# Pacing of the background QKV projection inside the attention loop (the `fill` / `target` schedule)

A Trainium2 kernel in raw Bass, reviewed for correctness before it was run.

## The reference

~~~python
import numpy as np
import jax
import jax.numpy as jnp
def _softmax(x, axis=-1):
    return jax.nn.softmax(x, axis=axis)
def _gelu(x):
    return jax.nn.gelu(x, approximate=True)
def _silu(x):
    return jax.nn.silu(x)
def _sigmoid(x):
    return jax.nn.sigmoid(x)
def _layernorm(x, axis=-1, eps=1e-05):
    m = jnp.mean(x, axis=axis, keepdims=True)
    v = jnp.var(x, axis=axis, keepdims=True)
    return (x - m) / jnp.sqrt(v + eps)
def _scatter_add(tgt, idx, src, axis=0):
    return tgt.at[idx].add(src)
def _segment_sum(src, seg, n):
    return jax.ops.segment_sum(src, seg, n)
kernel_name = 'mk_seq_preln_d1_jaxref_r4_43890f'
def setup_inputs(seed: int=0):
    np.random.seed(seed)
    _w = jnp.asarray
    def _L0_attn_setup():
        import jax, jax.numpy as jnp
        import numpy as np
        HEADS = 32
        key = jax.random.key(seed)
        ks = jax.random.split(key, 5)
        H = 1024
        B, S = (2, 512)
        w_scale = 1.0 / np.sqrt(H)
        return {'x': jax.random.normal(ks[0], (B, S, H), dtype=jnp.float32), 'attn_qkvw': jax.random.normal(ks[1], (H, 3 * H), dtype=jnp.float32) * w_scale, 'attn_qkvb': jax.random.normal(ks[2], (3 * H,), dtype=jnp.float32) * 0.02, 'attn_ow': jax.random.normal(ks[3], (H, H), dtype=jnp.float32) * w_scale, 'attn_ob': jax.random.normal(ks[4], (H,), dtype=jnp.float32) * 0.02}
    _L0_attn_in = _L0_attn_setup()
    def _L0_ffn_setup():
        import jax, jax.numpy as jnp
        import numpy as np
        D = 1024
        F = 2752
        B, S = (4, 512)
        key = jax.random.key(seed)
        k_x, k_g, k_u, k_d = jax.random.split(key, 4)
        scale = 0.02
        return {'x': jax.random.normal(k_x, (B, S, D), dtype=jnp.float32), 'W_gate': jax.random.normal(k_g, (F, D), dtype=jnp.float32) * scale, 'W_up': jax.random.normal(k_u, (F, D), dtype=jnp.float32) * scale, 'W_down': jax.random.normal(k_d, (D, F), dtype=jnp.float32) * scale}
    _L0_ffn_in = _L0_ffn_setup()
    _d = {'L0_attn_x': _L0_attn_in['x'], 'L0_attn_attn_qkvw': _L0_attn_in['attn_qkvw'], 'L0_attn_attn_qkvb': _L0_attn_in['attn_qkvb'], 'L0_attn_attn_ow': _L0_attn_in['attn_ow'], 'L0_attn_attn_ob': _L0_attn_in['attn_ob'], 'L0_ffn_W_gate': _L0_ffn_in['W_gate'], 'L0_ffn_W_up': _L0_ffn_in['W_up'], 'L0_ffn_W_down': _L0_ffn_in['W_down']}
    _x0 = _d['L0_attn_x']
    _d['L0_attn_x'] = jax.random.normal(jax.random.fold_in(jax.random.key(seed), 1), (2, 1024, 1024), dtype=_x0.dtype)
    del _x0
    return _d
def reference(L0_attn_x, L0_attn_attn_qkvw, L0_attn_attn_qkvb, L0_attn_attn_ow, L0_attn_attn_ob, L0_ffn_W_gate, L0_ffn_W_up, L0_ffn_W_down):
    def _L0_attn_ref(x, attn_qkvw, attn_qkvb, attn_ow, attn_ob):
        import jax, jax.numpy as jnp
        import numpy as np
        HEADS = 32
        B, S, H = x.shape
        hd = H // HEADS
        scale = 1.0 / np.sqrt(hd)
        qkv = x @ attn_qkvw + attn_qkvb
        qkv = qkv.reshape(B, S, 3, HEADS, hd)
        q = jnp.transpose(qkv[:, :, 0], (0, 2, 1, 3))
        k = jnp.transpose(qkv[:, :, 1], (0, 2, 1, 3))
        v = jnp.transpose(qkv[:, :, 2], (0, 2, 1, 3))
        scores = jnp.einsum('bhqd,bhkd->bhqk', q, k) * scale
        probs = jax.nn.softmax(scores, axis=-1)
        ctx = jnp.einsum('bhqk,bhkd->bhqd', probs, v)
        ctx = jnp.transpose(ctx, (0, 2, 1, 3)).reshape(B, S, H)
        return ctx @ attn_ow + attn_ob
    def _L0_ffn_ref(x, W_gate, W_up, W_down):
        import jax, jax.numpy as jnp
        import numpy as np
        D = 1024
        F = 2752
        B, S = (4, 512)
        out_shape = x.shape[:-1] + (W_down.shape[0],)
        xt = x.reshape(-1, x.shape[-1])
        up = xt @ W_up.T
        gate = jax.nn.silu(xt @ W_gate.T)
        y = gate * up @ W_down.T
        return y.reshape(out_shape)
    x = L0_attn_x
    x = x + _L0_attn_ref(_layernorm(x, axis=-1), L0_attn_attn_qkvw, L0_attn_attn_qkvb, L0_attn_attn_ow, L0_attn_attn_ob)
    x = x + _L0_ffn_ref(_layernorm(x, axis=-1), L0_ffn_W_gate, L0_ffn_W_up, L0_ffn_W_down)
    return x
_drawn_inputs = setup_inputs
def setup_inputs(seed=0):
    import zlib
    import numpy as np
    out = dict(_drawn_inputs(seed))
    spreads = {}
    factors = {'L0_attn_attn_qkvb': 2.756, 'L0_attn_attn_ob': 2.815}
    for name, (base, spread) in spreads.items():
        noise = np.random.default_rng([zlib.crc32(name.encode()), seed]).standard_normal(out[name].shape)
        drawn = base * np.exp(spread * noise) if base else spread * noise
        out[name] = jnp.asarray(drawn.astype(out[name].dtype))
    for name, factor in factors.items():
        out[name] = (out[name] * factor).astype(out[name].dtype)
    return out
~~~

## The kernel before

This version produced NaN or inf:

~~~text
NonfiniteError: k_d has 49152 nan elements, 50%
~~~

~~~python
import concourse.bass as bass
from concourse import mybir
from contextlib import ExitStack
B, S, H, HEADS, HD, F = 2, 1024, 1024, 32, 32, 2752
P = 128
KT = H // P
TT = S // P
NF = (F + P - 1) // P
FL = F - (NF - 1) * P
GH = 8
NG = HEADS // GH
VW = 66
NPU = 3
LAG = 2
AHEAD = 11
EPS = 1e-5
SCALE = HD ** -0.5
def program(nc, x, wqkv, bqk, bv, wo, bo, wg, wu, wd, ident, out):
    f32, f32r = mybir.dt.float32, mybir.dt.float32r
    ALU, ACT, AX = mybir.AluOpType, mybir.ActivationFunctionType, mybir.AxisListType
    queues = {"pe": [], "act": [], "dve": [], "pool": [], "sp": []}
    ctx = ExitStack()
    class Sem:
        def __init__(self, name):
            self.sem, self.n = ctx.enter_context(nc.semaphore(name)), 0
    sems = {}
    def sem(name):
        if name not in sems:
            sems[name] = Sem(name)
        return sems[name]
    def do(eng, fn, s=None, by=1):
        if s is None:
            queues[eng].append(fn)
            return None
        c = sem(s)
        queues[eng].append(lambda e: fn(e).then_inc(c.sem, by))
        c.n += by
        return (s, c.n)
    waited = {}
    def wait(eng, *values):
        for v in values:
            if v is None or waited.get((eng, v[0]), 0) >= v[1]:
                continue
            waited[eng, v[0]] = v[1]
            c, n = sems[v[0]].sem, v[1]
            queues[eng].append(lambda e, c=c, n=n: e.wait_ge(c, n))
    def dma(dst, src, s, eng="sp"):
        dst, src = (a.bitcast(f32) if a.dtype == f32r else a for a in (dst, src))
        return do(eng, lambda e: e.dma_start(dst, src), s, 16)
    def phase():
        for eng in queues:
            wait(eng, *[(k, c.n) for k, c in sems.items() if c.n])
    class Phase:
        def __init__(self):
            self.stack = ExitStack()
        def sb(self, name, shape, dt=f32):
            return self.stack.enter_context(nc.sbuf_tensor(name, shape, dt))
    with ctx:
        ps = [ctx.enter_context(nc.psum_tensor(f"ps{i}", [P, 512], f32)) for i in range(8)]
        keep = Phase()
        ctx.enter_context(keep.stack)
        idt = keep.sb("idt", [P, P])
        bqk_c = keep.sb("bqk_c", [P, 2 * KT])
        bv_b = keep.sb("bv_b", [P, H])
        bo_b = keep.sb("bo_b", [P, H])
        mv = keep.sb("mv", [P, TT, 2])
        st6 = keep.sb("st6", [P, TT, 12])
        rs = keep.sb("rs", [P, 5, TT])
        xh = keep.sb("xh", [P, KT, S], f32r)
        xl = keep.sb("xl", [P, KT, S], f32r)
        lnp = Phase()
        with lnp.stack:
            ln_x = lnp.sb("ln_x", [P, TT, H])
            ln_n = lnp.sb("ln_n", [P, 2, H])
        atp = Phase()
        with atp.stack:
            wh = atp.sb("wh", [P, 2, KT, 256], f32r)
            wl = atp.sb("wl", [P, 2, KT, 256], f32r)
            wraw = atp.sb("wraw", [P, KT, 256])
            qst = [atp.sb(f"qst{i}", [98, S], f32r) for i in range(3)]
            kst = [atp.sb(f"kst{i}", [98, S], f32r) for i in range(3)]
            stg = [atp.sb(f"stg{i}", [P, 2, 512], f32r) for i in range(2)]
            vt = [atp.sb(f"vt{i}", [P, TT, GH, VW], f32r) for i in range(2)]
            vtmp = atp.sb("vtmp", [P, 256])
            pu = [atp.sb(f"pu{i}", [P, 512]) for i in range(NPU)]
            ph = [atp.sb(f"ph{i}", [P, 512], f32r) for i in range(NPU)]
            pl = [atp.sb(f"pl{i}", [P, 512], f32r) for i in range(NPU)]
            uu = [atp.sb(f"uu{i}", [65, S]) for i in range(2)]
            mx = atp.sb("mx", [P, 2, TT, 2])
            mm = atp.sb("mm", [P, 2, TT])
            mh = atp.sb("mh", [TT, 2, P], f32r)
            ml = atp.sb("ml", [TT, 2, P], f32r)
        tail = Phase()
        with tail.stack:
            y = tail.sb("y", [P, TT, H])
            opp = Phase()
            with opp.stack:
                oraw = opp.sb("oraw", [P, KT, 256])
                oh = opp.sb("oh", [P, KT, H], f32r)
                ol = opp.sb("ol", [P, KT, H], f32r)
                ca = [opp.sb(f"ca{i}", [P, S]) for i in range(2)]
                cb = [opp.sb(f"cb{i}", [P, S]) for i in range(2)]
                cr = [opp.sb(f"cr{i}", [P, S]) for i in range(2)]
                zt = opp.sb("zt", [P, 256])
            l2p = Phase()
            with l2p.stack:
                l2_n = l2p.sb("l2_n", [P, 2, H])
            ffp = Phase()
            with ffp.stack:
                graw = [ffp.sb(f"graw{i}", [P, KT, P]) for i in range(2)]
                draw = ffp.sb("draw", [P, H])
                gh = [ffp.sb(f"gh{i}", [P, KT, P], f32r) for i in range(3)]
                gl = [ffp.sb(f"gl{i}", [P, KT, P], f32r) for i in range(3)]
                dh = [ffp.sb(f"dh{i}", [P, H], f32r) for i in range(3)]
                dl = [ffp.sb(f"dl{i}", [P, H], f32r) for i in range(3)]
                hh = [ffp.sb(f"hh{i}", [P, S], f32r) for i in range(4)]
                hl = [ffp.sb(f"hl{i}", [P, S], f32r) for i in range(4)]
                sg = [ffp.sb(f"sg{i}", [P, 512]) for i in range(2)]
                hf = [ffp.sb(f"hf{i}", [P, 512]) for i in range(2)]
        q_d = nc.dram_tensor("q_d", (B, HEADS, 96, S), f32, kind="Internal").ap()
        k_d = nc.dram_tensor("k_d", (B, HEADS, 96, S), f32, kind="Internal").ap()
        c_d = nc.dram_tensor("c_d", (B, 2, H, S), f32, kind="Internal").ap()
        z_d = nc.dram_tensor("z_d", (B, HEADS, S), f32, kind="Internal").ap()
        r_d = nc.dram_tensor("r_d", (B, HEADS, S), f32, kind="Internal").ap()
        dma(idt[:, :], ident, "d_const")
        dma(bqk_c[:, :], bqk, "d_const")
        dma(bv_b[:, :], bv.partition_broadcast(P), "d_const")
        const = dma(bo_b[:, :], bo.partition_broadcast(P), "d_const")
        def mm3(dst, ah, al, bh, bl, n, i, tag=None):
            for j, (l, r) in enumerate(((ah, bh), (al, bh), (ah, bl))):
                last = i == n - 1 and j == 2
                t = do("pe", lambda e, l=l, r=r, j=j, last=last: e.matmul(dst, l, r, start=(i == 0 and j == 0), stop=last),
                       tag if last else None)
            return t
        def layernorm(src, loaded, nbuf, bank0):
            for t in range(TT):
                wait("dve", loaded[t])
                for j in range(2):
                    a = do("dve", lambda e, t=t, j=j: e.bn_stats(st6[:, t, 6 * j:6 * j + 6], src[:, t, 512 * j:512 * j + 512]), "v_st")
            wait("dve", a)
            for t in range(TT):
                a = do("dve", lambda e, t=t: e.bn_aggr(mv[:, t, :], st6[:, t, :]), "v_st")
            wait("dve", a)
            v, s, r, u = rs[:, 0, :], rs[:, 1, :], rs[:, 2, :], rs[:, 3, :]
            a = do("dve", lambda e: e.tensor_scalar(v, mv[:, :, 1], EPS, None, ALU.add), "v_var")
            wait("act", a)
            b = do("act", lambda e: e.activation(s, v, ACT.Sqrt), "a_sd")
            wait("dve", b)
            c = do("dve", lambda e: e.reciprocal(r, s), "v_st")
            for k in range(1):
                wait("dve", c)
                c = do("dve", lambda e: e.tensor_tensor(u, r, r, ALU.mult), "v_st")
                wait("dve", c)
                c = do("dve", lambda e: e.tensor_tensor(u, u, v, ALU.mult), "v_st")
                wait("dve", c)
                c = do("dve", lambda e: e.tensor_scalar(u, u, -0.5, 1.5, ALU.mult, ALU.add), "v_st")
                wait("dve", c)
                c = do("dve", lambda e: e.tensor_tensor(rs[:, 4, :], r, u, ALU.mult), "v_st")
            wait("dve", c)
            tr = [None] * TT
            ev = [None] * (2 * TT)
            for t in range(TT):
                wait("dve", tr[t - 2] if t >= 2 else None)
                n = do("dve", lambda e, t=t: e.tensor_scalar(nbuf[:, t % 2, :], src[:, t, :], mv[:, t, 0:1], rs[:, 4, t:t + 1],
                                                             ALU.subtract, ALU.mult), "v_n")
                wait("pe", n, const)
                for g in range(2):
                    i = 2 * t + g
                    bk = ps[bank0 + i % 4]
                    wait("pe", ev[i - 4] if i >= 4 else None)
                    for k in range(4):
                        tr[t] = do("pe", lambda e, t=t, k=k, g=g, bk=bk: e.transpose(
                            bk[:, P * k:P * k + P], nbuf[:, t % 2, P * (4 * g + k):P * (4 * g + k) + P], idt[:, :]),
                            "p_tr" if k == 3 else None)
                    wait("act", tr[t])
                    pv = bk[:, :].rearrange("p (k c) -> p k c", k=4)
                    oh_, ol_ = (z[:, 4 * g:4 * g + 4, P * t:P * t + P] for z in (xh, xl))
                    a = do("act", lambda e, o=oh_, pv=pv: e.activation(o, pv, ACT.Copy), "a_xh")
                    wait("dve", a)
                    ev[i] = do("dve", lambda e, o=ol_, o2=oh_, pv=pv: e.tensor_tensor(o, pv, o2, ALU.subtract), "v_xl")
            return ev[-1]
        def attention(b):
            units = [(g, what) for g in range(NG) for what in (2, 0, 1)]
            w_ready, w_done = {}, {}
            raw_free = [None]
            def load_unit(i):
                g, what = units[i]
                slot = i % 2
                wait("sp", raw_free[0])
                d = dma(wraw[:, :, :], wqkv[what, g], "d_w")
                wait("pool", d, w_done.get(i - 2))
                a = do("pool", lambda e: e.tensor_scalar(wh[:, slot], wraw[:, :, :], 1.0, 0.0, ALU.mult, ALU.add), "g_wh")
                wait("dve", a, w_done.get(i - 2))
                raw_free[0] = w_ready[i] = do("dve", lambda e: e.tensor_tensor(wl[:, slot], wraw[:, :, :], wh[:, slot], ALU.subtract), "v_wl")
            nload = [0]
            def loaded(i):
                while nload[0] <= min(i, len(units) - 1):
                    load_unit(nload[0])
                    nload[0] += 1
            bank_free = [None]
            stg_free, nstg = [None, None], [0]
            qk_ready = {}
            v_ready = {}
            v_free = {}
            bgb = ps[6]
            def v_group(g):
                i = 3 * g
                loaded(i + 1)
                vv = vt[g % 2]
                wait("pe", w_ready[i])
                for t in range(TT):
                    wait("pe", bank_free[0])
                    for k in range(KT):
                        z = slice(P * t, P * t + P)
                        a = mm3(bgb[:, 0:256], xh[:, k, z], xl[:, k, z], wh[:, i % 2, k, :], wl[:, i % 2, k, :], KT, k, "p_v")
                        yield 1.5
                    wait("dve", a, v_free.get(g - 2))
                    wait("act", v_free.get(g - 2))
                    wait("dve", sem_last("v_vl"), sem_last("a_vh"))
                    c = do("dve", lambda e, g=g: e.tensor_tensor(vtmp[:, :], bgb[:, 0:256], bv_b[:, 256 * g:256 * g + 256], ALU.add), "v_v")
                    bank_free[0] = c
                    wait("act", c)
                    src = vtmp[:, :].rearrange("p (h d) -> p h d", d=HD)
                    hi, lo = vv[:, t, :, 0:HD], vv[:, t, :, HD:2 * HD]
                    c = do("act", lambda e, hi=hi, src=src: e.activation(hi, src, ACT.Copy), "a_vh")
                    wait("dve", c)
                    v_ready[g] = do("dve", lambda e, hi=hi, lo=lo, src=src: e.tensor_tensor(lo, src, hi, ALU.subtract), "v_vl")
                w_done[i] = a
            def sem_last(name):
                c = sems.get(name)
                return (name, c.n) if c and c.n else None
            def qk_chunk(c, what):
                i = 3 * (c // 2) + 1 + what
                loaded(i + (c % 2))
                wait("pe", w_ready[i])
                cols = slice(P * (c % 2), P * (c % 2) + P)
                for half in range(2):
                    z = slice(512 * half, 512 * half + 512)
                    wait("pe", bank_free[0])
                    for k in range(KT):
                        a = mm3(bgb[:, :], wh[:, i % 2, k, cols], wl[:, i % 2, k, cols], xh[:, k, z], xl[:, k, z], KT, k, "p_qk")
                        yield 3
                    sl = nstg[0] % 2
                    nstg[0] += 1
                    bias = bqk_c[:, KT * what + c:KT * what + c + 1]
                    wait("act", a, stg_free[sl], const)
                    d = do("act", lambda e, sl=sl, bias=bias: e.activation(stg[sl][:, 0, :], bgb[:, :], ACT.Identity, bias=bias), "a_qh")
                    wait("dve", d, stg_free[sl])
                    bank_free[0] = d = do("dve", lambda e, sl=sl, bias=bias: e.scalar_tensor_tensor(
                        stg[sl][:, 1, :], bgb[:, :], bias, stg[sl][:, 0, :], ALU.add, ALU.subtract), "v_ql")
                    wait("sp", d)
                    hs = slice(4 * c, 4 * c + 4)
                    dst, three = (q_d, (0, 0, 1)) if what == 0 else (k_d, (0, 1, 0))
                    for r, part in enumerate(three):
                        for h in range(4 * c, 4 * c + 4):
                            o = HD * (h - 4 * c)
                            d = dma(dst[b, h, HD * r:HD * r + HD, z], stg[sl][o:o + HD, part, :], f"d_stg{sl}")
                    stg_free[sl] = d
                    qk_ready.setdefault(c, []).append(d)
                if c % 2:
                    w_done[i] = a
            def background():
                for c in range(1, KT):
                    if c % 2 == 0:
                        yield from v_group(c // 2)
                    yield from qk_chunk(c, 0)
                    yield from qk_chunk(c, 1)
            st_done, stack_ready, m_ready = {}, {}, {}
            st_free, a_free, pv_free = [None] * 2, [None] * 2, [None] * 2
            p_free = [None] * NPU
            u_free = [None] * 2
            seen = {"a": 0, "st": 0}
            ones = []
            for i in range(3):
                ones.append(do("dve", lambda e, i=i: e.memset(kst[i][96:98, :].bitcast(f32), -1.0), "v_one"))
            for i in range(2):
                ones.append(do("dve", lambda e, i=i: e.memset(vt[i][:, :, :, 64:65].bitcast(f32), 1.0), "v_one"))
            def load_stack(j):
                if j >= HEADS:
                    return
                wait("sp", *qk_ready[j // 4], st_done.get(j - 3))
                dma(qst[j % 3][0:96, :], q_d[b, j], f"d_st{j % 3}")
                stack_ready[j] = dma(kst[j % 3][0:96, :], k_d[b, j], f"d_st{j % 3}")
            def scores(j, t, half):
                wait("pe", stack_ready[j])
                if True:
                    n = seen["a"] % 2
                    seen["a"] += 1
                    bk = ps[2 + n]
                    wait("pe", a_free[n])
                    a = do("pe", lambda e, half=half, bk=bk: e.matmul(
                        bk[:, :], qst[j % 3][0:96, P * t:P * t + P], kst[j % 3][0:96, 512 * half:512 * half + 512],
                        start=True, stop=True), "p_a")
                    wait("dve", a)
                    a_free[n] = do("dve", lambda e, half=half, bk=bk: e.reduce_max(mx[:, j % 2, t, half:half + 1], bk[:, :], AX.X), "v_mx")
                if t == TT - 1 and half == 1:
                    wait("dve", a_free[0], a_free[1])
                    a = do("dve", lambda e: e.reduce_max(mm[:, j % 2, :], mx[:, j % 2, :, :], AX.X), "v_mm")
                    wait("pe", a, bank7[0])
                    a = do("pe", lambda e: e.transpose(ps[7][0:TT, 0:P], mm[:, j % 2, :], idt[:, :]), "p_m")
                    wait("dve", a, m_ready.get(j - 2))
                    c = do("dve", lambda e: e.tensor_copy(mh[:, j % 2, :], ps[7][0:TT, 0:P]), "v_mh")
                    wait("dve", c)
                    c = do("dve", lambda e: e.tensor_tensor(ml[:, j % 2, :], ps[7][0:TT, 0:P], mh[:, j % 2, :], ALU.subtract), "v_ml")
                    bank7[0] = c
                    wait("sp", c)
                    dma(qst[j % 3][96:97, :], mh[:, j % 2, :], f"d_m{j % 2}")
                    m_ready[j] = dma(qst[j % 3][97:98, :], ml[:, j % 2, :], f"d_m{j % 2}")
            bank7 = [None]
            pend = []
            def probs(j, t, half):
                if t == 0:
                    wait("pe", m_ready[j], *ones)
                if True:
                    n = seen["st"]
                    seen["st"] += 1
                    bk, sl = ps[n % 2], n % NPU
                    wait("pe", st_free[n % 2])
                    a = do("pe", lambda e, half=half, bk=bk: e.matmul(
                        bk[:, :], kst[j % 3][:, P * t:P * t + P], qst[j % 3][:, 512 * half:512 * half + 512],
                        start=True, stop=True), "p_st")
                    st_done[j] = a
                    wait("act", a, p_free[sl])
                    e1 = do("act", lambda e, sl=sl, bk=bk: e.activation(pu[sl][:, :], bk[:, :], ACT.Exp, scale=SCALE), "a_p")
                    st_free[n % 2] = e2 = do("act", lambda e, sl=sl, bk=bk: e.activation(ph[sl][:, :], bk[:, :], ACT.Exp, scale=SCALE), "a_ph")
                    eng = "pool" if n % 16 in POOL_PL else "dve"
                    wait(eng, e2, p_free[sl])
                    d = do(eng, lambda e, sl=sl: e.tensor_tensor(pl[sl][:, :], pu[sl][:, :], ph[sl][:, :], ALU.subtract),
                           "g_pl" if eng == "pool" else "v_pl")
                    pend.append((j, t, half, sl, e2, d))
            def context(j, t, half, sl, ready_h, ready_l):
                g = j // GH
                bk = ps[4 + half]
                vv = vt[g % 2][:, t, j % GH, 0:65]
                if t == 0:
                    wait("pe", pv_free[half], v_ready[g])
                wait("pe", ready_h)
                do("pe", lambda e: e.matmul(bk[0:65, :], vv, ph[sl][:, :], start=(t == 0), stop=False))
                wait("pe", ready_l)
                a = do("pe", lambda e: e.matmul(bk[0:65, :], vv, pl[sl][:, :], start=False, stop=(t == TT - 1)), "p_pv")
                p_free[sl] = a
                if t == TT - 1:
                    if j % GH == GH - 1:
                        v_free[g] = a
                    n = j % 2
                    wait("act", a, u_free[n])
                    pv_free[half] = c = do("act", lambda e: e.activation(uu[n][:, 512 * half:512 * half + 512], bk[0:65, :], ACT.Copy), "a_u")
                    if half == 1:
                        wait("sp", c)
                        dma(c_d[b, 0, HD * j:HD * j + HD, :], uu[n][0:HD, :], f"d_u{n}")
                        dma(c_d[b, 1, HD * j:HD * j + HD, :], uu[n][HD:2 * HD, :], f"d_u{n}")
                        u_free[n] = dma(z_d[b, j:j + 1, :], uu[n][64:65, :], f"d_u{n}")
            def run(gen):
                for _ in gen:
                    pass
            loaded(0)
            run(v_group(0))
            run(qk_chunk(0, 0))
            run(qk_chunk(0, 1))
            load_stack(0)
            load_stack(1)
            marks = [(0, 0), (16, 96), (48, 288), (80, 384), (112, 576), (144, 672), (176, 864), (208, 960)]
            def target(s):
                for (s0, w0), (s1, w1) in zip(marks, marks[1:]):
                    if s <= s1:
                        return w0 + (w1 - w0) * (s - s0) / (s1 - s0)
                return 1e9
            bg, spent = background(), 0
            def fill(s):
                nonlocal spent
                while spent < target(s):
                    w = next(bg, None)
                    if w is None:
                        break
                    spent += w
            for i in range(2 * AHEAD):
                scores(i // 16, i // 2 % TT, i % 2)
            for u in range(2 * HEADS * TT):
                j, t, half = u // 16, u // 2 % TT, u % 2
                if u % 16 == 0:
                    load_stack(j + 2)
                probs(j, t, half)
                n = u + 2 * AHEAD
                if n < 2 * HEADS * TT:
                    scores(n // 16, n // 2 % TT, n % 2)
                if len(pend) > LAG:
                    context(*pend.pop(0))
                fill((u + 1) / 2)
            while pend:
                context(*pend.pop(0))
        def project(b):
            d = dma(zt[:, :], z_d[b].rearrange("h (a n) -> (h a) n", n=256), "d_z")
            wait("dve", d)
            c = do("dve", lambda e: e.reciprocal(zt[:, :], zt[:, :]), "v_r")
            wait("sp", c)
            rdone = dma(r_d[b].rearrange("h (a n) -> (h a) n", n=256), zt[:, :], "d_r")
            xd = [dma(y[:, t, :], x[b, P * t:P * t + P, :], f"d_x{t}") for t in range(TT)]
            free = [None, None]
            o_free = [None]
            cready, oready = {}, {}
            def half(n):
                wait("sp", o_free[0])
                a = dma(oraw[:, :, :], wo[n], "d_o")
                wait("pool", a)
                z = slice(256 * n, 256 * n + 256)
                a = do("pool", lambda e: e.tensor_scalar(oh[:, :, z], oraw[:, :, :], 1.0, 0.0, ALU.mult, ALU.add), "g_oh")
                wait("dve", a)
                o_free[0] = oready[n] = do("dve", lambda e: e.tensor_tensor(ol[:, :, z], oraw[:, :, :], oh[:, :, z], ALU.subtract), "v_ol")
            half(0)
            for c in range(KT):
                n = c % 2
                wait("sp", free[n], rdone)
                z = slice(P * c, P * c + P)
                dma(ca[n][:, :], c_d[b, 0, z, :], f"d_c{n}")
                dma(cb[n][:, :], c_d[b, 1, z, :], f"d_c{n}")
                for i in range(4):
                    d = dma(cr[n][HD * i:HD * i + HD, :], r_d[b, 4 * c + i, :].partition_broadcast(HD), f"d_c{n}")
                wait("dve", d)
                a = do("dve", lambda e: e.tensor_tensor(ca[n][:, :], ca[n][:, :], cb[n][:, :], ALU.add), "v_c")
                wait("dve", a)
                a = do("dve", lambda e: e.tensor_tensor(ca[n][:, :], ca[n][:, :], cr[n][:, :], ALU.mult), "v_c")
                wait("act", a)
                a = do("act", lambda e: e.activation(xh[:, c, :], ca[n][:, :], ACT.Copy), "a_ch")
                wait("dve", a)
                free[n] = cready[c] = do("dve", lambda e: e.tensor_tensor(xl[:, c, :], ca[n][:, :], xh[:, c, :], ALU.subtract), "v_cl")
                if c in (1, 3, 5):
                    half((c + 1) // 2)
            ybo = []
            for t in range(TT):
                wait("pool", xd[t], const)
                ybo.append(do("pool", lambda e, t=t: e.tensor_tensor(y[:, t, :], y[:, t, :], bo_b[:, :], ALU.add), "g_y"))
            bfree = [None] * 4
            ydone = []
            i = 0
            for t in range(TT):
                for hf_ in range(2):
                    z = slice(512 * hf_, 512 * hf_ + 512)
                    bk = ps[i % 4]
                    wait("pe", bfree[i % 4], oready[2 * hf_], oready[2 * hf_ + 1])
                    for c in range(KT):
                        wait("pe", cready[c])
                        q = slice(P * t, P * t + P)
                        a = mm3(bk[:, :], xh[:, c, q], xl[:, c, q], oh[:, c, z], ol[:, c, z], KT, c, "p_o")
                    wait("dve", a, ybo[t])
                    bfree[i % 4] = a = do("dve", lambda e, t=t, z=z, bk=bk: e.tensor_tensor(y[:, t, z], bk[:, :], y[:, t, z], ALU.add), "v_y")
                    i += 1
                ydone.append(a)
            return ydone
        def ffn(b):
            width = [P] * (NF - 1) + [FL]
            graw_free, gready, gfree = [None] * 2, {}, {}
            draw_free, dready, dfree = [None], {}, {}
            def load_gu(i):
                if i >= 2 * NF:
                    return
                f, w = divmod(i, 2)[0], width[i // 2]
                src = (wg, wu)[i % 2]
                r, sl = graw[i % 2], i % 3
                wait("sp", graw_free[i % 2])
                a = dma(r[:, :, :], src[f], f"d_g{i % 2}")
                wait("act", a, gfree.get(i - 3))
                a = do("act", lambda e: e.activation(gh[sl][:, :, :], r[:, :, :], ACT.Copy), "a_gh")
                wait("dve", a, gfree.get(i - 3))
                graw_free[i % 2] = gready[i] = do("dve", lambda e: e.tensor_tensor(gl[sl][:, :, :], r[:, :, :], gh[sl][:, :, :], ALU.subtract), "v_gl")
            def load_d(f):
                if f >= NF:
                    return
                sl, w = f % 3, width[f]
                wait("sp", draw_free[0])
                a = dma(draw[0:w, :], wd[P * f:P * f + w, :], "d_d")
                wait("pool", a, dfree.get(f - 3))
                a = do("pool", lambda e: e.tensor_scalar(dh[sl][0:w, :], draw[0:w, :], 1.0, 0.0, ALU.mult, ALU.add), "g_dh")
                wait("pool", a)
                draw_free[0] = dready[f] = do("pool", lambda e: e.tensor_tensor(dl[sl][0:w, :], draw[0:w, :], dh[sl][0:w, :], ALU.subtract), "g_dl")
            gfree_b = [None] * 4
            hready, hfree = {}, {}
            sg_free, hf_free = [None] * 2, [None] * 2
            yfree, ny = [None] * 4, [0]
            last = {}
            def gate_up(f):
                w = width[f]
                for what in range(2):
                    i = 2 * f + what
                    wait("pe", gready[i])
                    for half in range(2):
                        z = slice(512 * half, 512 * half + 512)
                        bk = ps[2 * what + half]
                        wait("pe", gfree_b[2 * what + half])
                        for k in range(KT):
                            a = mm3(bk[0:w, :], gh[i % 3][:, k, 0:w], gl[i % 3][:, k, 0:w], xh[:, k, z], xl[:, k, z], KT, k, "p_g")
                        if what == 0:
                            wait("act", a, sg_free[half])
                            gfree_b[half] = sgd[half] = do("act", lambda e, half=half, bk=bk: e.activation(
                                sg[half][0:w, :], bk[0:w, :], ACT.Silu), "a_sg")
                        else:
                            wait("dve", a, sgd[half], hf_free[half])
                            gfree_b[2 + half] = sg_free[half] = c = do("dve", lambda e, half=half, bk=bk: e.tensor_tensor(
                                hf[half][0:w, :], bk[0:w, :], sg[half][0:w, :], ALU.mult), "v_h")
                            wait("act", c, hfree.get(f - 4))
                            c = do("act", lambda e, half=half, z=z: e.activation(hh[f % 4][0:w, z], hf[half][0:w, :], ACT.Copy), "a_hh")
                            wait("dve", c, hfree.get(f - 4))
                            hf_free[half] = c = do("dve", lambda e, half=half, z=z: e.tensor_tensor(
                                hl[f % 4][0:w, z], hf[half][0:w, :], hh[f % 4][0:w, z], ALU.subtract), "v_hl")
                            hready.setdefault(f, []).append(c)
                    gfree[i] = a
            def down(fs):
                for t in range(TT):
                    for half in range(2):
                        n = ny[0] % 4
                        ny[0] += 1
                        bk = ps[4 + n]
                        z = slice(512 * half, 512 * half + 512)
                        q = slice(P * t, P * t + P)
                        wait("pe", yfree[n])
                        for i, f in enumerate(fs):
                            w = width[f]
                            wait("pe", *hready[f], dready[f])
                            a = mm3(bk[:, :], hh[f % 4][0:w, q], hl[f % 4][0:w, q], dh[f % 3][0:w, z], dl[f % 3][0:w, z], len(fs), i, "p_y")
                        wait("dve", a, last.get((t, half)))
                        last[t, half] = yfree[n] = do("dve", lambda e, t=t, z=z, bk=bk: e.tensor_tensor(y[:, t, z], bk[:, :], y[:, t, z], ALU.add), "v_y")
                    if fs[-1] == NF - 1:
                        wait("sp", yfree[n], last[t, 0])
                        dma(out[b, P * t:P * t + P, :], y[:, t, :], "d_out")
                for f in fs:
                    hfree[f] = dfree[f] = a
            sgd = [None] * 2
            groups = [[f, f + 1] for f in range(0, NF, 2)]
            for i in range(3):
                load_gu(i)
            load_d(0)
            load_d(1)
            todo = []
            for f in range(NF):
                gate_up(f)
                load_gu(2 * f + 3)
                load_gu(2 * f + 4)
                if todo and f % 2 == 0:
                    fs = todo.pop(0)
                    down(fs)
                    load_d(fs[-1] + 1)
                    load_d(fs[-1] + 2)
                if f % 2 == 1:
                    todo.append(groups[f // 2])
            for fs in todo:
                down(fs)
        for b in range(B):
            loads = [dma(ln_x[:, t, :], x[b, P * t:P * t + P, :], f"d_x{t}") for t in range(TT)]
            layernorm(ln_x, loads, ln_n, 0)
            phase()
            attention(b)
            phase()
            ydone = project(b)
            phase()
            layernorm(y, ydone, l2_n, 0)
            phase()
            ffn(b)
            phase()
        block = ctx.enter_context(nc.Block())
        def play(name):
            def body(e):
                for fn in queues[name]:
                    fn(e)
            return body
        block.tensor(play("pe"))
        block.scalar(play("act"))
        block.vector(play("dve"))
        block.gpsimd(play("pool"))
        block.sync(play("sp"))
POOL_PL = (1, 4, 7, 10, 13)
def kernel(L0_attn_x, L0_attn_attn_qkvw, L0_attn_attn_qkvb, L0_attn_attn_ow, L0_attn_attn_ob,
           L0_ffn_W_gate, L0_ffn_W_up, L0_ffn_W_down):
    import numpy as np
    import concourse.bacc as bacc
    from concourse.bass_utils import run_bass_kernel_spmd
    c = np.ascontiguousarray
    qkvb = np.asarray(L0_attn_attn_qkvb)
    def rows_first(w):
        pad = np.zeros((NF * P, H), w.dtype)
        pad[:F] = w
        return c(pad.reshape(NF, P, KT, P).transpose(0, 3, 2, 1))
    arrays = {
        "x": c(np.asarray(L0_attn_x)),
        "wqkv": c(np.asarray(L0_attn_attn_qkvw).reshape(KT, P, 3, NG, 256).transpose(2, 3, 1, 0, 4)),
        "bqk": c(qkvb[:2 * H].reshape(2 * KT, P).T),
        "bv": c(qkvb[2 * H:]),
        "wo": c(np.asarray(L0_attn_attn_ow).reshape(KT, P, 4, 256).transpose(2, 1, 0, 3)),
        "bo": c(np.asarray(L0_attn_attn_ob)),
        "wg": rows_first(np.asarray(L0_ffn_W_gate)),
        "wu": rows_first(np.asarray(L0_ffn_W_up)),
        "wd": c(np.asarray(L0_ffn_W_down).T),
        "ident": np.eye(P, dtype=np.float32),
    }
    nc = bacc.Bacc("TRN2", target_bir_lowering=False, num_devices=1)
    args = [nc.dram_tensor(f"in_{n}", a.shape, mybir.dt.from_np(a.dtype), kind="ExternalInput").ap() for n, a in arrays.items()]
    args.append(nc.dram_tensor("out_0", (B, S, H), mybir.dt.float32, kind="ExternalOutput").ap())
    program(nc, *args)
    r = run_bass_kernel_spmd(nc, [{f"in_{n}": a for n, a in arrays.items()}], core_ids=[0])
    return r.results[0]["out_0"]
~~~

## The change

The attention loop interleaves score, probability and context matmuls with a generator that projects the later heads' Q, K and V. `fill` advances that generator along a work schedule, so that each 128-column chunk is finished by the time its first head is loaded from `q_d` and `k_d`. The change keeps the generator four work units ahead of the schedule. The chunk's closing evacuation and store are then queued, and their completion values recorded, before `load_stack` collects them.

~~~diff
--- before.py
+++ after.py
@@ -367,9 +367,9 @@
                 return 1e9
             bg, spent = background(), 0
             def fill(s):
                 nonlocal spent
-                while spent < target(s):
+                while spent < target(s) + 4:
                     w = next(bg, None)
                     if w is None:
                         break
                     spent += w
~~~

## The check

The check is the build for the chip, then a run in the instruction-level simulator with its race detector on. The run must end, and the outputs must be finite and agree with the reference within bounds. The ways it can end:

A. it passes
B. a data race: two accesses to the same memory (SBUF, PSUM or DRAM) that nothing orders, a PSUM bank conflict among them
C. a semaphore race: a wait that different increments can meet, or an increment or clear that is not ordered with a wait and can change what the wait sees
D. deadlock or hang: instructions wait on each other for ever, whether the build finds the cycle, the simulator stops, or the run times out
E. NaN or inf turns up in an output or on the way
F. wrong values: finite, but they differ from the reference by more than the check allows
G. a read of memory that was never written or still holds another tile's data, or an access out of bounds
H. the build refuses the kernel: no space, an operand or instruction that the hardware rules do not allow, or a check of the builder such as low-precision accumulation
I. the chip stops the program with an error

## The review, before the run

**The earlier failure.** 49152 is 96 × 512, half of one head's `k_d[b, j]`. `qk_chunk` yields after each k step, so the evacuation and DMAs behind the last `yield 3` are emitted only at the following `next(bg)`. Chunk 1 costs 2 × 2 × 8 × 3 = 96 units, and `target(16)` is 96. The old loop stopped exactly there, so `load_stack(4)` found three entries in `qk_ready[1]` and read an unwritten half.

**Does +4 close every deadline?** `load_stack(4c)` is emitted at u = 64c−32, after `fill(32c-16)`.
- The deadlines s = 16, 48, 80, 112, 144, 176, 208 are exactly the marks.
- Cumulative work is 96, 288, 384, 576, 672, 864, 960: a V group is 8 × 8 × 1.5 = 96 and a Q/K pair is 96. All sums are exact in floating point.
- At each mark `spent` equals the target and is below target + 4, so another `next` runs the tail. At 960 the tail runs and the generator ends with `None`.
- `qk_ready[c]` then holds all four entries, alternating `d_stg0` and `d_stg1`.

**Dependencies read while queues are built, now reached slightly earlier.**
- `v_free.get(g - 2)`: group 2 starts once the target passes 380, near u = 157. Context entry 127, the end of head 7, is emitted at u = 129. Group 3 starts near u = 285, against u = 257. Both values exist.
- `w_done.get(i - 2)`: unit 3g+1 is loaded in `v_group(g)`, after K of group g−1. Unit 3g+2 follows the V group, and unit 3g+3 follows the odd Q chunk. These depend only on order inside the generator, which is unchanged.
- `v_ready[1]` is complete by about s = 32; `context` for head 8 is emitted at u = 130.
- `st_done.get(j - 3)`: `load_stack(j + 2)` at u = 16j sees the last probs matmul of head j−1.
- `m_ready[j]` is set at u = 16j−7, before probs at 16j. `scores` of head j+1 starts at u = 16j−6, after its load at 16(j−1).

**Slots.** Probs n uses slot n%3, and context n−3 was emitted one trip earlier with LAG 2. The ACT write of `pu`/`ph` waits on `p_free[sl]`, and that matmul waited on the `pl` subtraction.

**PSUM.** Banks 0–1 hold probs, 2–3 scores, 4–5 context, 6 background, 7 the max transpose. Where ACT and DVE both read a bank (`bgb`, layernorm), DVE waits for ACT. The Trainium skill's PSUM page makes such overlap an error per bank and quadrant; none is left here.

**Semaphores.** Waits on shared DMA counters use the last value of a set: 12 transfers on `d_stg`, 2 on `d_st`, 3 on `d_u`, 6 on `d_c`. The next set is issued only after the earlier one was consumed. This matters because intermediate DMA counts do not identify landed bytes (the skill's DMA page).

**Deadlock.** Every wait names an increment already emitted, so emission order is itself a valid execution.

**Later phases, which the earlier run never reached.**
- `project`: `free[n]` covers `ca`, `cb` and `cr`; `rdone` orders `r_d`; `ybo` orders the bias add before the DVE add.
- `ffn`: `gfree[2f]` and `gfree[2f+1]` are set before `load_gu(2f+3)` and `load_gu(2f+4)`. `dfree[f-3]` and `hfree[f-4]` exist when read. NF = 22 is even, and the last width of 64 is sliced on the matmul operands that carry it.
- Overlaid SBUF scopes are separated by `phase()`, which waits on every counter on every engine. The `-1.0` and `1.0` rows are rewritten for each batch.

**Numerics.** The stacks form qh·kh + qh·kl + ql·kh minus a split max. V keeps high and low columns plus a ones column for the denominator. Weight and bias layouts match the reference.

**Build.** Only emission order moves; the earlier version already built.

Least trust: the unexecuted tail (`project`, `ffn`) and the f32r split's accuracy against an unknown bound. In the changed area, it is the hand-matched `marks`, which check out exactly.

Chances: A 0.88, B 0.03, C 0.01, D 0.01, E 0.02, F 0.03, G 0.01, H 0.005, I 0.005.
Forecast: A.

## The result

The version failed with a data race.

~~~text
RaceCondition: Single-core race (core 0)
READ(ca1) without proper synchronization with prior op WRITE(ca1) that updates d_c1 to 16, but this READ only waited on d_c1 >= 0. The prior op is SDMA packets on HWDGE queue of SP (qSPDynamicHW) engines 0,1,2,3,4,5,6,7,8,9,10,11,12,13,14,15 (#649 on engine 0).
Prior Instruction I-34703 :  SP DMACopy out=[dt.float32@ca1_set:[[1024, 128], [1, 1024]]] in=[dt.float32@c_d_set+131072:[[1024, 128], [1, 1024]]] queue=qSPDynamicHW mode=Copy oob_is_err=True cce_op=AluOpType.bypass single_packet=False ant_dge_precooked=True  update:S[d_c1]+=16
Current Instruction I-27526 : DVE TensorTensor wait:S[d_c0]>=96 out=[dt.float32@ca1_set:[[1024, 128], [1, 1024]]] in=[dt.float32@ca1_set:[[1024, 128], [1, 1024]], dt.float32@cb1_set:[[1024, 128], [1, 1024]]] op=AluOpType.add  update:S[v_c]++1
~~~

## The repair

A later version passed the same check. Against the failing version:

~~~diff
--- before.py
+++ after.py
@@ -406,8 +406,7 @@
                 a = do("pool", lambda e: e.tensor_scalar(oh[:, :, z], oraw[:, :, :], 1.0, 0.0, ALU.mult, ALU.add), "g_oh")
                 wait("dve", a)
                 o_free[0] = oready[n] = do("dve", lambda e: e.tensor_tensor(ol[:, :, z], oraw[:, :, :], oh[:, :, z], ALU.subtract), "v_ol")
-            half(0)
-            for c in range(KT):
+            def normalised(c):
                 n = c % 2
                 wait("sp", free[n], rdone)
                 z = slice(P * c, P * c + P)
@@ -423,6 +422,9 @@
                 a = do("act", lambda e: e.activation(xh[:, c, :], ca[n][:, :], ACT.Copy), "a_ch")
                 wait("dve", a)
                 free[n] = cready[c] = do("dve", lambda e: e.tensor_tensor(xl[:, c, :], ca[n][:, :], xh[:, c, :], ALU.subtract), "v_cl")
+            half(0)
+            for c in range(KT):
+                normalised(c)
                 if c in (1, 3, 5):
                     half((c + 1) // 2)
             ybo = []
~~~

## Why

The fault is in `project`, which the change did not touch. Four instructions of its `c` loop are queued as lambdas that read the loop's own variables, for example `do("dve", lambda e: e.tensor_tensor(ca[n][:, :], ca[n][:, :], cb[n][:, :], ALU.add), "v_c")`. No `n=n` or `c=c` default freezes them.

The lambdas do not run in the loop. `do` appends them to `queues[eng]`, and `play` calls them after `program` has walked every phase. By then the variables of that `project` call hold their last values: `n` is 7 % 2 = 1. `c` is 7, both from this loop and from the later `for c in range(KT)` of the matmuls.

The rest of the trip is bound at once. `dma(ca[n][:, :], ...)` evaluates its arguments when it is called, and `wait` freezes `c=c, n=n`. So the DMAs and waits follow trip `c`, while the add, the multiply, the ACT copy and the subtraction of every trip work on `ca[1]`, `cb[1]`, `cr[1]`, `xh[:, 7, :]` and `xl[:, 7, :]`.

The message counts out.
- A trip issues six DMAs on `d_c{n}`: one to `ca`, one to `cb`, four to `cr`. That is 96, so `wait:S[d_c0]>=96` belongs to trip c = 0 of batch 0; c = 2 would wait for 192.
- That instruction names `ca1` and `cb1`, the wrong pair.
- The prior write takes `d_c1` to 16 and reads `c_d_set+131072`. 131072 is 128 × 1024, so it is the first DMA of c = 1, batch 0.
- At c = 1, `free[1]` is still `None`, so SP issues this DMA straight after c = 0's loads, with no wait on DVE. Of the two load counters the DVE add has waited on `d_c0` and not on `d_c1`, which the tool states as `d_c1 >= 0`. Nothing orders the pair.

The repair moves the loop body into `def normalised(c)`. Each call has its own `n` and `c`, so its lambdas keep that trip's values. No wait is added: the existing `wait("dve", d)` now guards the buffer that is read. The `normalised(c)` call in the loop keeps the old order, and `half` already was a function with its own `n` and `z`. This cures the fault rather than silencing the check. With the old binding, chunks 0 to 6 of `xh` and `xl` would never receive the context and would still hold layernorm output, so the values would be wrong even without a race. The run stopped before showing that.

The `+ 4` in `fill` has nothing to do with the race. The failing run got past batch 0's attention, where the earlier version had read NaN from `k_d`, and the passing version keeps it. The loop in `project` is identical in the version before the change, whose run ended earlier. Adding `n=n, c=c` defaults to the four lambdas should do the same as the repair (not run).

## On a chip

Yes, by the code: every trip would compute on `ca[1]` and write only chunk 7 of `xh` and `xl`, so the output projection would use stale layernorm data for the other chunks, whatever the timing. The first trip's add could also read `ca[1]` before its DMA has landed, since the Trainium skill's DMA page says only the full completion count shows that the data is there. No chip run is shown.

## The review in hindsight

The work on the changed lines held up: the marks, the tail after the last `yield`, and the conclusion that `+ 4` gives the one more `next` in time. By the printed numbers that `next` comes at least one trip before each mark, because the target then is at most 3 below it, so at each mark but the last `spent` is already past the target. The failing run reached `project`, so the `k_d` fault was gone.

The step that went wrong is "`project`: `free[n]` covers `ca`, `cb` and `cr`". It took the `n` inside the queued lambdas to be the trip's `n`. The review checked what is read "while queues are built", but not what is read when the queues are played. Its deadlock argument from emission order is likewise about waits, not operands.

The code shows the fault without a run. The `ybo` lambda a few lines below carries `t=t`, and the one that writes `y` carries `t=t, z=z, bk=bk`. The four lambdas of the `c` loop use `ca[n]`, `cb[n]`, `cr[n]`, `xh[:, c, :]` and `xl[:, c, :]` and carry nothing. In `half`, `context` and `load_unit` the missing defaults are harmless, because each call has its own frame. This loop body sits directly in `project`.

"Least trust: the unexecuted tail (`project`, `ffn`)" pointed at the right place, but it named no fault there, set the accuracy of the f32r split beside it, and B got 0.03.

## What to carry to other kernels

When instructions are queued as lambdas and played later, check for each one that every variable it names that is assigned again before the queues are played (here `n`, set inside the loop, as well as the loop's `c`) is frozen by a default argument or belongs to a function call made for that trip. Waits and DMA operands evaluated at queueing time can be right while the compute operands are those of the last trip, so a wait on one buffer's semaphore stands before a read of another buffer. When a change lets a run pass an earlier failure, read the phases behind it as new code, since no run has vouched for them.
